# A change to a kernel

A Trainium2 kernel in Tile for eight cores. Each change is traced through the code before it is run; then its result is given, and at the end why.

## The inputs

From the reference program:

~~~python
kernel_name = 'mk_conv_seq_d2_conv_nchw512_2d7994'
~~~

The reference program's inputs, by name, type and shape, before any split over the cores:

~~~text
x: bfloat16 [8, 512, 32, 32]
L0_conv_gn_w: bfloat16 [512]
L0_conv_gn_b: bfloat16 [512]
L0_conv_qkv_w: bfloat16 [1536, 512]
L0_conv_out_w: bfloat16 [512, 512]
L0_conv_out_b: bfloat16 [512]
L1_conv_gn_scale: bfloat16 [512]
L1_conv_gn_bias: bfloat16 [512]
L1_conv_wq: bfloat16 [512, 512]
L1_conv_bq: bfloat16 [512]
L1_conv_wk: bfloat16 [512, 512]
L1_conv_bk: bfloat16 [512]
L1_conv_wv: bfloat16 [512, 512]
L1_conv_bv: bfloat16 [512]
L1_conv_wp: bfloat16 [512, 512]
L1_conv_bp: bfloat16 [512]
~~~

## The kernel

This version passes the check below.

~~~python
import concourse.bass as bass
import concourse.tile as tile
from concourse import mybir
from concourse.libnrt import PhysicalAddress, logical_to_physical_core_id, get_dma_mask_from_physical
BF = mybir.dt.bfloat16
F32 = mybir.dt.float32
I32 = mybir.dt.int32
ET = mybir.EngineType
ACT = mybir.ActivationFunctionType
OP = mybir.AluOpType
AX = mybir.AxisListType
C = 512
N = 1024
SCALE = float(C) ** -0.5
LO, HI = 1e-18, 1e18
def input_shard_spec():
    return {"x": (("core_a", "core_b", "hbm"), None, None, None)}
def kernel(tc, ins, outs):
    nc = tc.nc
    out = outs[0]
    ov = out.rearrange("b (t p) h w -> b p t (h w)", p=128)
    vcopy = nc.vector.tensor_copy
    acopy = nc.scalar.copy
    with tc.sbuf_pool(name="keep", bufs=1) as kp, tc.sbuf_pool(name="ptp", bufs=2) as ptp, \
            tc.sbuf_pool(name="small", bufs=3) as sm, \
            tc.psum_pool(name="psS", bufs=3) as psS, tc.psum_pool(name="psM", bufs=2) as psM, \
            tc.manual_schedule(engines={ET.PE}):
        l0_cm = tc.sbuf_pool(name="l0", bufs=1)
        lp0 = l0_cm.__enter__()
        def mm(dt=F32, n=512):
            return psM.tile([128, n], dt, tag="mm", name="mm")
        def st():
            return psS.tile([128, 2, 512], F32, tag="s", name="s")
        x = lp0.tile([128, 4, N], BF, name="x")
        xv = ins["x"][0].rearrange("(t p) h w -> p t (h w)", p=128)
        prg = lp0.tile([8, 128], BF, name="prg")
        prm = lp0.tile([24, 128], BF, name="prm")
        names = ["L0_conv_gn_w", "L0_conv_gn_b", "L0_conv_out_b", "L1_conv_gn_scale", "L1_conv_gn_bias",
                 "L1_conv_bq", "L1_conv_bv", "L1_conv_bp"]
        def load_row(dst, nm):
            nc.gpsimd.dma_start(out=dst, in_=ins[nm].rearrange("(t p) -> t p", p=128))
        for k in range(2):
            load_row(prg[4 * k:4 * k + 4, :], names[k])
        wT = lp0.tile([128, 3, 4, C], BF, name="wT")
        def load_qkv(t, heads):
            for hd in heads:
                r = hd * 192 + t * 64
                nc.sync.dma_start_transpose(out=wT[:, t, :, hd * 64:hd * 64 + 64], in_=ins["L0_conv_qkv_w"][r:r + 64, :])
        nc.scalar.preload_act_table_set("natural_log_exp_and_others")
        for eng, t in ((nc.sync, 0), (nc.scalar, 1), (nc.sync, 3), (nc.scalar, 2)):
            eng.dma_start(out=x[:, t, :], in_=xv[:, t, :])
        ident = kp.tile([128, 128], BF, name="ident")
        ident_f = kp.tile([128, 128], F32, name="ident_f")
        gmat = kp.tile([128, 8, 16], F32, name="gmat")
        nc.gpsimd.memset(ident_f[:], 1.0)
        nc.gpsimd.affine_select(out=ident_f[:], in_=ident_f[:], compare_op=OP.is_equal, fill=0.0, base=0,
                                pattern=[[-1, 128]], channel_multiplier=1)
        nc.gpsimd.tensor_copy(ident[:], ident_f[:])
        gmat2 = kp.tile([128, 8, 16], F32, name="gmat2")
        nc.gpsimd.memset(gmat[:], 1.0 / 16.0)
        nc.gpsimd.affine_select(out=gmat[:], in_=gmat[:], compare_op=OP.is_ge, fill=0.0, base=0,
                                pattern=[[-16, 8], [0, 16]], channel_multiplier=1)
        nc.gpsimd.affine_select(out=gmat[:], in_=gmat[:], compare_op=OP.is_ge, fill=0.0, base=15,
                                pattern=[[16, 8], [0, 16]], channel_multiplier=-1)
        nc.gpsimd.tensor_scalar(gmat2[:], gmat[:], 0.5, None, OP.mult)
        gm = [g[:].rearrange("p a b -> p (a b)") for g in (gmat, gmat2)]
        for k in range(6):
            load_row(prm[4 * k:4 * k + 4, :], names[k + 2])
        for t, heads in ((1, (0, 1)), (0, (0, 1)), (2, range(4)), (1, (2, 3)), (0, (2, 3)), (2, range(4, 8)),
                         (1, range(4, 8)), (0, range(4, 8))):
            load_qkv(t, heads)
        wq1 = lp0.tile([128, 4, C], BF, name="wq1")
        wk1 = lp0.tile([128, 4, C], BF, name="wk1")
        wv1 = lp0.tile([128, 4, C], BF, name="wv1")
        for tl, nm in ((wq1, "L1_conv_wq"), (wk1, "L1_conv_wk"), (wv1, "L1_conv_wv")):
            nc.sync.dma_start(out=tl[:], in_=ins[nm].rearrange("(t p) c -> p t c", p=128))
        woT = lp0.tile([128, 4, C], BF, name="woT")
        wpT = lp0.tile([128, 4, C], BF, name="wpT")
        for tl, nm in ((woT, "L0_conv_out_w"), (wpT, "L1_conv_wp")):
            nc.sync.dma_start_transpose(out=tl[:], in_=ins[nm][:, :])
        ones = kp.tile([128, 128], F32, name="ones")
        nc.gpsimd.memset(ones[:], 1.0)
        junk = kp.tile([128, N], BF, name="junk")
        def stats_dve(mv, t, src):
            n = src.free_size() // 512
            b6 = sm.tile([128, n, 6], F32, tag=f"b6{n}", name="b6", bufs=4)
            for k in range(n):
                nc.vector.bn_stats(b6[:, k, :], src[:, k * 512:k * 512 + 512])
            nc.vector.bn_aggr(mv[:, 0:2, t], b6[:])
            nc.vector.scalar_tensor_tensor(mv[:, 1, t:t + 1], mv[:, 0, t:t + 1], mv[:, 0, t:t + 1], mv[:, 1, t:t + 1],
                                           OP.mult, OP.add)
        def stats_act(mv, t, src, n):
            nc.scalar.activation(junk[:, 0:n], src, ACT.Identity, scale=1.0 / n, accum_out=mv[:, 0, t:t + 1])
            nc.scalar.activation(junk[:, 0:n], src, ACT.Square, scale=float(n) ** -0.5, accum_out=mv[:, 1, t:t + 1])
        def group_norm(mvs, eps, gw, gb, nm):
            gp = mm()
            for k, mv in enumerate(mvs):
                nc.tensor.matmul(gp[:, 0:8], lhsT=gm[len(mvs) - 1], rhs=mv[:].rearrange("p a b -> p (a b)"),
                                 start=k == 0, stop=k == len(mvs) - 1)
            g = sm.tile([128, 4], F32, name="g" + nm, tag="g")
            m2 = sm.tile([128, 4], F32, name="m2" + nm, tag="m2")
            nc.vector.tensor_copy(g[:], gp[:, 0:4])
            nc.vector.tensor_tensor(m2[:], g[:], gp[:, 0:4], OP.mult)
            var = sm.tile([128, 4], F32, name="var" + nm, tag="var")
            nc.vector.scalar_tensor_tensor(var[:], gp[:, 4:8], eps, m2[:], OP.add, OP.subtract)
            mw = sm.tile([128, 4], F32, name="mw" + nm, tag="mw")
            nc.vector.tensor_tensor(mw[:], g[:], pv[:, gw:gw + 4], OP.mult)
            rs = sm.tile([128, 4], F32, name="rs" + nm, tag="rs")
            nc.vector.tensor_scalar(var[:], var[:], eps, None, OP.max)
            nc.scalar.activation(rs[:], var[:], ACT.Ln)
            nc.scalar.activation(rs[:], rs[:], ACT.Exp, scale=-0.5)
            a = kp.tile([128, 4], F32, name="a" + nm)
            nc.vector.tensor_tensor(mw[:], rs[:], mw[:], OP.mult)
            nc.vector.tensor_tensor(a[:], rs[:], pv[:, gw:gw + 4], OP.mult)
            b = kp.tile([128, 4], F32, name="b" + nm)
            nc.vector.tensor_tensor(b[:], pv[:, gb:gb + 4], mw[:], OP.subtract)
            return a, b
        def normalize(dst, src, a, b, sl):
            for t in range(4):
                if t != 3:
                    nc.vector.tensor_scalar(dst[:, t, sl], src[:, t, sl], a[:, t:t + 1], b[:, t:t + 1], OP.mult, OP.add)
                else:
                    nc.scalar.activation(dst[:, t, sl], src[:, t, sl], ACT.Identity, scale=a[:, t:t + 1], bias=b[:, t:t + 1])
        H = [slice(0, 512), slice(512, 1024)]
        mv0 = kp.tile([128, 2, 4], F32, name="mv0")
        stats_act(mv0, 3, x[:, 3, :], N)
        for t in (0, 1, 2):
            stats_dve(mv0, t, x[:, t, :])
        pv = kp.tile([128, 32], F32, name="pv")
        pvb = kp.tile([128, 32], BF, name="pvb")
        G0W, G0B, O0B, G1W, G1B, BQ, BV, BP = [4 * k for k in range(8)]
        h0 = lp0.tile([128, 4, N], BF, name="h0")
        qT = lp0.tile([128, 4, N], BF, name="qT")
        kT = lp0.tile([128, 4, N], BF, name="kT")
        vA = lp0.tile([128, 8, 8, 65], BF, name="vA")
        nc.gpsimd.memset(vA[:, :, :, 64:65], 1.0)
        oN = lp0.tile([128, 4, 8, 128], BF, name="oN")
        oT = lp0.tile([128, 4, N], BF, name="oT")
        rinv0 = kp.tile([128, 8, 2, 4], F32, name="rinv0")
        def proj_qk(t, p, ih):
            dst = (qT, kT)[t]
            ps = mm()
            for ct in range(4):
                nc.tensor.matmul(ps[:], lhsT=wT[:, t, ct, p * 128:p * 128 + 128], rhs=h0[:, ct, H[ih]],
                                 start=ct == 0, stop=ct == 3)
            vcopy(dst[:, p, H[ih]], ps[:])
        def proj_v(jt, g):
            ps = mm(n=256)
            for ct in range(4):
                nc.tensor.matmul(ps[:], lhsT=h0[:, ct, jt * 128:jt * 128 + 128], rhs=wT[:, 2, ct, g * 256:g * 256 + 256],
                                 start=ct == 0, stop=ct == 3)
            vcopy(vA[:, jt, 4 * g:4 * g + 4, 0:64], ps[:].rearrange("p (h d) -> p h d", h=4))
        pts = {}
        def scores(p, ih, jts):
            if (p, ih) not in pts:
                pts[p, ih] = ptp.tile([128, 2, 8, 512], BF, tag="pt", name="pt")
            pt = pts[p, ih]
            ss = []
            for jt in jts:
                s = st()
                ss.append(s)
                for h in range(2):
                    nc.tensor.matmul(s[:, h, :], lhsT=kT[64 * h:64 * h + 64, p, jt * 128:jt * 128 + 128],
                                     rhs=qT[64 * h:64 * h + 64, p, H[ih]], start=True, stop=True)
            for s, jt in zip(ss, jts):
                nc.scalar.activation(pt[:, :, jt, :], s[:], ACT.Exp, scale=SCALE)
        def attend(p, ih, h):
            pt = pts[p, ih]
            hd = 2 * p + h
            ps = psM.tile([128, 4, 65], F32, tag="mm", name="av")
            for it in range(4):
                for jt in range(8):
                    nc.tensor.matmul(ps[:, it, :], lhsT=pt[:, h, jt, it * 128:it * 128 + 128],
                                     rhs=vA[:, jt, hd, :], start=jt == 0, stop=jt == 7)
            rv = rinv0[:, hd, ih, :]
            nc.vector.reciprocal(rv, ps[:, :, 64])
            nc.vector.tensor_tensor(oN[:, p, ih * 4:ih * 4 + 4, h * 64:h * 64 + 64], ps[:, :, 0:64],
                                    rv.unsqueeze(2).to_broadcast([128, 4, 64]), OP.mult)
        def otrans(p, ih):
            nc.sync.dma_start_transpose(out=oT[:, p, H[ih]].rearrange("c (t i) -> c t i", t=4),
                                        in_=oN[:, p, ih * 4:ih * 4 + 4, :].rearrange("i t c -> i (t c)"))
        def otrans_pe(p, ih):
            tp = psM.tile([128, 4, 128], BF, tag="mm", name="otp")
            for it in range(4):
                nc.tensor.transpose(tp[:, it, :], oN[:, p, ih * 4 + it, :], ident[:])
            vcopy(oT[:, p, H[ih]], tp[:].rearrange("p a b -> p (a b)"))
        A = kp.tile([128, 4, C], BF, name="A")
        BT = kp.tile([128, 4, C], BF, name="BT")
        def fold(dst, cts, l, r):
            ps = st()
            for u, ct in enumerate(cts):
                for o in range(4):
                    nc.tensor.matmul(ps[:, u, :], lhsT=l[:, o, ct * 128:ct * 128 + 128], rhs=r[:, o, :], start=o == 0, stop=o == 3)
            acopy(dst[:, cts[0]:cts[-1] + 1, :], ps[:, 0:len(cts), :])
        def fold_mm(dst, ct, l, r):
            ps = mm()
            for o in range(4):
                nc.tensor.matmul(ps[:], lhsT=l[:, o, ct * 128:ct * 128 + 128], rhs=r[:, o, :], start=o == 0, stop=o == 3)
            vcopy(dst[:, ct, :], ps[:])
        x1 = kp.tile([128, 4, N], BF, name="x1")
        mv1 = [kp.tile([128, 2, 4], F32, name=f"mv1_{k}") for k in range(2)]
        def out_proj(d, ih):
            ps = mm()
            for p in range(4):
                nc.tensor.matmul(ps[:], lhsT=woT[:, p, d * 128:d * 128 + 128], rhs=oT[:, p, H[ih]], start=p == 0, stop=p == 3)
            nc.vector.scalar_tensor_tensor(x1[:, d, H[ih]], ps[:], pv[:, O0B + d:O0B + d + 1], x[:, d, H[ih]], OP.add, OP.add)
            if d < 2 + ih:
                stats_act(mv1[ih], d, x1[:, d, H[ih]], 512)
            else:
                stats_dve(mv1[ih], d, x1[:, d, H[ih]])
        def check_sums():
            r = rinv0[:].rearrange("p a b c -> p (a b c)")
            ge = sm.tile([128, 64], F32, name="ge", bufs=1)
            nc.vector.tensor_scalar(ge[:], r, LO, None, OP.is_ge)
            cnt = sm.tile([128, 1], F32, name="cnt", bufs=1)
            nc.vector.scalar_tensor_tensor(ge[:], r, HI, ge[:], OP.is_le, OP.mult, accum_out=cnt[:])
            ps = mm()
            nc.tensor.matmul(ps[0:1, 0:1], lhsT=cnt[:], rhs=ones[:, 0:1], start=True, stop=True)
            flag = sm.tile([1, 1], I32, name="flag", bufs=1)
            nc.vector.tensor_scalar(flag[:], ps[0:1, 0:1], 8191.5, None, OP.is_lt)
            return flag
        def safe_attention():
            with tc.For_i(0, 4) as p:
                ks = sm.tile([128, N], BF, tag="pr", name="ks", bufs=4)
                vcopy(ks[:], kT[:, bass.ds(p, 1), :].rearrange("c a n -> c (a n)"))
                vs = sm.tile([128, 8, 2, 65], BF, name="vs", bufs=1)
                vcopy(vs[:], vA[:, :, bass.ds(p * 2, 2), :])
                with tc.For_i(0, N, 128) as i0:
                    qs = sm.tile([128, 128], BF, name="qs", bufs=1)
                    vcopy(qs[:], qT[:, bass.ds(p, 1), bass.ds(i0, 128)].rearrange("c a n -> c (a n)"))
                    on = sm.tile([128, 128], BF, name="on", bufs=1)
                    for h in range(2):
                        hs = slice(64 * h, 64 * h + 64)
                        s = st()
                        for u in range(2):
                            nc.tensor.matmul(s[:, u, :], lhsT=qs[hs, :], rhs=ks[hs, H[u]], start=True, stop=True)
                        sf = s[:].rearrange("p a b -> p (a b)")
                        nm = sm.tile([128, 1], F32, tag="nm", name="nm")
                        nc.vector.reduce_max(out=nm[:], in_=sf, axis=AX.X, negate=True)
                        nc.vector.tensor_scalar(nm[:], nm[:], SCALE, None, OP.mult)
                        e = sm.tile([128, N], BF, tag="pr", name="e", bufs=4)
                        nc.scalar.activation(e[:], sf, ACT.Exp, bias=nm[:], scale=SCALE)
                        tp = psM.tile([128, 8, 128], BF, tag="mm", name="etp")
                        for jt in range(8):
                            nc.tensor.transpose(tp[:, jt, :], e[:, jt * 128:jt * 128 + 128], ident[:])
                        eT = sm.tile([128, 8, 128], BF, tag="pr", name="eT", bufs=4)
                        vcopy(eT[:], tp[:])
                        o = mm()
                        for jt in range(8):
                            nc.tensor.matmul(o[:, 0:65], lhsT=eT[:, jt, :], rhs=vs[:, jt, h, :], start=jt == 0, stop=jt == 7)
                        rv = sm.tile([128, 1], F32, tag="rv", name="rv")
                        nc.vector.reciprocal(rv[:], o[:, 64:65])
                        nc.vector.tensor_scalar(on[:, hs], o[:, 0:64], rv[:], None, OP.mult)
                    tp = psM.tile([128, 4, 128], BF, tag="mm", name="otp")
                    nc.tensor.transpose(tp[:, 0, :], on[:], ident[:])
                    vcopy(oT[:, bass.ds(p, 1), bass.ds(i0, 128)].rearrange("c a n -> c (a n)"), tp[:, 0, :])
        bias1 = kp.tile([128, 8], F32, name="bias1")
        def fold_bias():
            ps = mm()
            vcopy(pvb[:], pv[:])
            for ct in range(4):
                for o in range(4):
                    nc.tensor.matmul(ps[:, ct:ct + 1], lhsT=wk1[:, o, ct * 128:ct * 128 + 128],
                                     rhs=pvb[:, BQ + o:BQ + o + 1], start=o == 0, stop=o == 3)
            for ct in range(4):
                for o in range(4):
                    nc.tensor.matmul(ps[:, 4 + ct:5 + ct], lhsT=wpT[:, o, ct * 128:ct * 128 + 128],
                                     rhs=pvb[:, BV + o:BV + o + 1], start=o == 0, stop=o == 3)
            vcopy(bias1[:], ps[:, 0:8])
            nc.vector.tensor_tensor(bias1[:, 4:8], bias1[:, 4:8], pv[:, BP:BP + 4], OP.add)
        def load_params(src, lo, n):
            pps = st()
            prm_f = pps[:].rearrange("p a b -> p (a b)").bitcast(BF)
            nc.tensor.transpose(prm_f[:, 0:n], src[:], ident[0:n, 0:n])
            vcopy(pv[:, lo:lo + n], prm_f[:, 0:n])
        warm = kp.tile([128, 512], BF, name="warm")
        nc.vector.memset(warm[:], 1.0)
        def warm_up(n):
            w = st()
            for _ in range(n):
                nc.tensor.matmul(w[:, 0, :], lhsT=warm[:, 0:128], rhs=warm[:], start=True, stop=True)
        load_params(prg, 0, 8)
        warm_up(6)
        a0, b0 = group_norm([mv0], 1e-5, G0W, G0B, "0")
        for ih in range(2):
            normalize(h0, x, a0, b0, H[ih])
        warm_up(6)
        proj_qk(1, 0, 0)
        proj_qk(0, 0, 0)
        proj_qk(1, 0, 1)
        def U(f, *a):
            return lambda: f(*a)
        def PK(t, p, ih):
            return 1.05, lambda: proj_qk(t, p, ih)
        def PV(jts, g):
            return [(0.53, U(proj_v, jt, g)) for jt in jts]
        def AT(p, ih):
            return [(1.1, U(attend, p, ih, h)) for h in range(2)] + [(0.0, U(otrans, p, ih))]
        fill = {
            (0, 0): [PK(0, 0, 1), (0.1, U(load_params, prm, 8, 24))] + PV(range(8), 0),
            (0, 1): [PK(1, 1, 0), PK(0, 1, 0)] + AT(0, 0) + PV(range(0, 2), 1),
            (1, 0): [PK(1, 1, 1), PK(0, 1, 1)] + AT(0, 1) + PV(range(2, 5), 1),
            (1, 1): [PK(1, 2, 0), PK(0, 2, 0)] + AT(1, 0) + PV(range(5, 8), 1),
            (2, 0): [PK(1, 2, 1), PK(0, 2, 1)] + AT(1, 1),
            (2, 1): [PK(1, 3, 0), PK(0, 3, 0)] + AT(2, 0),
            (3, 0): [PK(1, 3, 1), PK(0, 3, 1)] + AT(2, 1) + [(0.8, fold_bias)],
            (3, 1): [(1.05, U(fold_mm, A, 0, wq1, wk1))] + AT(3, 0),
        }
        for p in range(4):
            for ih in range(2):
                total = sum(c for c, _ in fill[p, ih])
                q = list(fill[p, ih])
                done = 0.0
                for k in range(4):
                    scores(p, ih, (2 * k, 2 * k + 1))
                    while q and (k == 3 or done + q[0][0] / 2 <= total * (k + 1) / 4):
                        c, f = q.pop(0)
                        done += c
                        f()
        fold(A, (1, 2), wq1, wk1)
        attend(3, 1, 0)
        attend(3, 1, 1)
        fold(A, (3,), wq1, wk1)
        flag = check_sums()
        otrans_pe(3, 1)
        unsafe = nc.values_load(flag[:], engines=(ET.PE, ET.DVE, ET.Activation, ET.Pool, ET.SP), min_val=0, max_val=1)
        with tc.If(unsafe > 0):
            safe_attention()
        for ih in range(2):
            for d in range(4):
                out_proj(d, ih)
        fold(BT, (0, 1), wv1, wpT)
        a1, b1 = group_norm(mv1, 1e-6, G1W, G1B, "1")
        h1 = kp.tile([128, 4, N], BF, name="h1")
        for ih in range(2):
            normalize(h1, x1, a1, b1, H[ih])
        fold(BT, (2, 3), wv1, wpT)
        l0_cm.__exit__(None, None, None)
        l1_cm = tc.sbuf_pool(name="l1", bufs=1, reuse_waits="tile")
        lp1 = l1_cm.__enter__()
        x1b = lp1.tile([128, 4, N], BF, name="x1b")
        for t in range(4):
            nc.gpsimd.tensor_scalar(x1b[:, t, :], x1[:, t, :], 1.0, bias1[:, 4 + t:5 + t], OP.mult, OP.add)
        q1 = lp1.tile([128, 4, N], BF, name="q1")
        v1 = lp1.tile([128, 8, C], BF, name="v1")
        y = lp1.tile([128, 4 * N], BF, name="y")
        p1 = ptp.tile([128, 8, N], BF, tag="pt", name="p1")
        land = lp1.tile([128, 7, 4 * N], BF, name="land")
        pr = {}
        def l1_q(ih, ct):
            ps = mm()
            for c in range(4):
                nc.tensor.matmul(ps[:], lhsT=A[:, c, ct * 128:ct * 128 + 128], rhs=h1[:, c, H[ih]], start=c == 0, stop=c == 3)
            nc.vector.tensor_scalar(q1[:, ct, H[ih]], ps[:], bias1[:, ct:ct + 1], SCALE, OP.add, OP.mult)
        def l1_s(it):
            s = st()
            for c in range(4):
                for u in range(2):
                    nc.tensor.matmul(s[:, u, :], lhsT=q1[:, c, it * 128:it * 128 + 128], rhs=h1[:, c, H[u]],
                                     start=c == 0, stop=c == 3)
            sf = s[:].rearrange("p a b -> p (a b)")
            nm = sm.tile([128, 1], F32, tag="nm", name="nm")
            nc.vector.reduce_max(out=nm[:], in_=sf, axis=AX.X, negate=True)
            pr[it] = sm.tile([128, N], BF, tag="pr", name="pr", bufs=4)
            l = sm.tile([128, 1], F32, tag="l", name="l")
            nc.scalar.activation(pr[it][:], sf, ACT.Exp, bias=nm[:], scale=1.0, accum_out=l[:])
            rv = sm.tile([128, 1], F32, tag="rv", name="rv")
            nc.vector.reciprocal(rv[:], l[:])
            nc.vector.tensor_scalar(pr[it][:], pr[it][:], rv[:], None, OP.mult)
        def l1_t(it):
            tp = (psS if it > 3 else psM).tile([128, 8, 128], BF, tag="s" if it > 3 else "mm", name="ptr")
            for jt in range(8):
                nc.tensor.transpose(tp[:, jt, :], pr[it][:, jt * 128:jt * 128 + 128], ident[:])
            (acopy if it in (4, 6) else vcopy)(p1[:, :, it * 128:it * 128 + 128], tp[:])
        def l1_v(jt):
            ps = st()
            for u in range(2):
                for c in range(4):
                    nc.tensor.matmul(ps[:, u, :], lhsT=h1[:, c, (jt + u) * 128:(jt + u) * 128 + 128], rhs=BT[:, c, :],
                                     start=c == 0, stop=c == 3)
            acopy(v1[:, jt:jt + 2, :], ps[:])
        pieces = []
        def l1_out(ct, k, lo, n):
            ps = psM.tile([128, k, n], F32, tag="mm", name="o")
            for u in range(k):
                for jt in range(8):
                    nc.tensor.matmul(ps[:, u, :], lhsT=v1[:, jt, (ct + u) * 128:(ct + u) * 128 + 128],
                                     rhs=p1[:, jt, lo:lo + n], start=jt == 0, stop=jt == 7)
            sl = slice(lo, lo + n)
            at = slice(lo * 4 + ct * n, lo * 4 + (ct + k) * n)
            nc.vector.tensor_tensor(y[:, at].rearrange("p (c n) -> p c n", c=k), ps[:], x1b[:, ct:ct + k, sl], OP.add)
            pieces.append((range(ct, ct + k), sl, at))
        for ct in range(4):
            l1_q(0, ct)
        for f in (U(l1_s, 0), U(l1_v, 0), U(l1_s, 1), U(l1_v, 2), U(l1_t, 0), U(l1_s, 2), U(l1_v, 4), U(l1_t, 1),
                  U(l1_s, 3), U(l1_v, 6), U(l1_t, 2), U(l1_q, 1, 0), U(l1_q, 1, 1), U(l1_q, 1, 2), U(l1_t, 3),
                  U(l1_q, 1, 3), U(l1_out, 0, 1, 0, 512), U(l1_out, 1, 1, 0, 512), U(l1_s, 4), U(l1_s, 5),
                  U(l1_out, 2, 1, 0, 512), U(l1_out, 3, 1, 0, 512), U(l1_t, 4), U(l1_s, 6), U(l1_t, 5), U(l1_s, 7),
                  U(l1_out, 0, 2, 512, 256), U(l1_t, 6), U(l1_out, 2, 1, 512, 256), U(l1_t, 7), U(l1_out, 3, 1, 512, 256),
                  U(l1_out, 0, 2, 768, 256), U(l1_out, 2, 1, 768, 256), U(l1_out, 3, 1, 768, 256)):
            f()
        with tc.collective(replica_groups=[list(range(8))], shared_outs=[land[:]], sems=len(pieces)) as cc:
            for arm in tc.SwitchCoreId([ET.Pool, ET.SP], n=128):
                rank = arm.logical % 8
                root = logical_to_physical_core_id(arm.logical - rank, arm.node_id_4)
                rpa = PhysicalAddress.from_phys(root, node_id=arm.node_id_4)
                if rank == 0:
                    cc.wait_entry_barrier(synchronizes=[land[:]])
                    n = sum(bin(get_dma_mask_from_physical(
                        logical_to_physical_core_id(arm.logical + r, arm.node_id_4), root)).count("1") for r in range(1, 8))
                    for s, (cts, sl, at) in enumerate(pieces):
                        nc.sync.dma_start(out=ov[0, :, cts.start:cts.stop, sl],
                                          in_=y[:, at].rearrange("p (c n) -> p c n", c=len(cts)))
                        cc.wait_inc(cc.sems[s], n, acquire=[land[:, :, at]])
                        w = (at.stop - at.start) // len(cts)
                        for u, c in enumerate(cts):
                            nc.sync.dma_start(out=ov[1:8, :, c, sl].rearrange("b p n -> p b n"),
                                              in_=land[:, :, at.start + u * w:at.start + u * w + w])
                else:
                    mask = get_dma_mask_from_physical(arm.pa.phys, root)
                    for s, (cts, sl, at) in enumerate(pieces):
                        cc.remote_dma(land[:, rank - 1, at], y[:, at], remote_sem=cc.sems[s],
                                      pid=rpa.pnc, routing_id=rpa.rid, dma_engine_mask=mask)
        l1_cm.__exit__(None, None, None)
~~~

## The check

Each version is built for the chip and then run in the instruction-level simulator with its race detector on. The run must end, and the outputs must be finite and agree with the reference within bounds. A version can fail by a data race, a semaphore race, a deadlock, NaN or inf, wrong values, a read of memory that it has not written, or a refusal by the build. The simulator fills memory that was never written with NaN and refuses most reads of bytes that still belong to an earlier tile. Tile gives a tile its slot at its first write; tiles of one tag take their slots in the order in which the code first writes them, while other ready work may be reordered; a deadlock over slots is found when the kernel is built.

## Change 1, to the kernel above

~~~diff
--- before.py
+++ after.py
@@ -81,14 +81,18 @@
         ones = kp.tile([128, 128], F32, name="ones")
         nc.gpsimd.memset(ones[:], 1.0)
         junk = kp.tile([128, N], BF, name="junk")
-        def stats_dve(mv, t, src):
+        def stats_dve(mv, t, src, act=False):
             n = src.free_size() // 512
             b6 = sm.tile([128, n, 6], F32, tag=f"b6{n}", name="b6", bufs=4)
             for k in range(n):
                 nc.vector.bn_stats(b6[:, k, :], src[:, k * 512:k * 512 + 512])
             nc.vector.bn_aggr(mv[:, 0:2, t], b6[:])
-            nc.vector.scalar_tensor_tensor(mv[:, 1, t:t + 1], mv[:, 0, t:t + 1], mv[:, 0, t:t + 1], mv[:, 1, t:t + 1],
-                                           OP.mult, OP.add)
+            if act:
+                nc.scalar.activation(mv[:, 1, t:t + 1], mv[:, 0, t:t + 1], ACT.Identity, scale=mv[:, 0, t:t + 1],
+                                     bias=mv[:, 1, t:t + 1])
+            else:
+                nc.vector.scalar_tensor_tensor(mv[:, 1, t:t + 1], mv[:, 0, t:t + 1], mv[:, 0, t:t + 1], mv[:, 1, t:t + 1],
+                                               OP.mult, OP.add)
         def stats_act(mv, t, src, n):
             nc.scalar.activation(junk[:, 0:n], src, ACT.Identity, scale=1.0 / n, accum_out=mv[:, 0, t:t + 1])
             nc.scalar.activation(junk[:, 0:n], src, ACT.Square, scale=float(n) ** -0.5, accum_out=mv[:, 1, t:t + 1])
@@ -125,7 +129,7 @@
         mv0 = kp.tile([128, 2, 4], F32, name="mv0")
         stats_act(mv0, 3, x[:, 3, :], N)
         for t in (0, 1, 2):
-            stats_dve(mv0, t, x[:, t, :])
+            stats_dve(mv0, t, x[:, t, :], t < 2)
         pv = kp.tile([128, 32], F32, name="pv")
         pvb = kp.tile([128, 32], BF, name="pvb")
         G0W, G0B, O0B, G1W, G1B, BQ, BV, BP = [4 * k for k in range(8)]
@@ -151,19 +155,18 @@
                                  start=ct == 0, stop=ct == 3)
             vcopy(vA[:, jt, 4 * g:4 * g + 4, 0:64], ps[:].rearrange("p (h d) -> p h d", h=4))
         pts = {}
-        def scores(p, ih, jts):
-            if (p, ih) not in pts:
-                pts[p, ih] = ptp.tile([128, 2, 8, 512], BF, tag="pt", name="pt")
-            pt = pts[p, ih]
+        def scores(batch):
             ss = []
-            for jt in jts:
+            for p, ih, jt in batch:
                 s = st()
                 ss.append(s)
                 for h in range(2):
                     nc.tensor.matmul(s[:, h, :], lhsT=kT[64 * h:64 * h + 64, p, jt * 128:jt * 128 + 128],
                                      rhs=qT[64 * h:64 * h + 64, p, H[ih]], start=True, stop=True)
-            for s, jt in zip(ss, jts):
-                nc.scalar.activation(pt[:, :, jt, :], s[:], ACT.Exp, scale=SCALE)
+            for s, (p, ih, jt) in zip(ss, batch):
+                if (p, ih) not in pts:
+                    pts[p, ih] = ptp.tile([128, 2, 8, 512], BF, tag="pt", name="pt")
+                nc.scalar.activation(pts[p, ih][:, :, jt, :], s[:], ACT.Exp, scale=SCALE)
         def attend(p, ih, h):
             pt = pts[p, ih]
             hd = 2 * p + h
@@ -291,32 +294,31 @@
         def U(f, *a):
             return lambda: f(*a)
         def PK(t, p, ih):
-            return 1.05, lambda: proj_qk(t, p, ih)
+            return 1.05, 16 * p + (4 if t else 8) * ih, U(proj_qk, t, p, ih)
         def PV(jts, g):
-            return [(0.53, U(proj_v, jt, g)) for jt in jts]
-        def AT(p, ih):
-            return [(1.1, U(attend, p, ih, h)) for h in range(2)] + [(0.0, U(otrans, p, ih))]
-        fill = {
-            (0, 0): [PK(0, 0, 1), (0.1, U(load_params, prm, 8, 24))] + PV(range(8), 0),
-            (0, 1): [PK(1, 1, 0), PK(0, 1, 0)] + AT(0, 0) + PV(range(0, 2), 1),
-            (1, 0): [PK(1, 1, 1), PK(0, 1, 1)] + AT(0, 1) + PV(range(2, 5), 1),
-            (1, 1): [PK(1, 2, 0), PK(0, 2, 0)] + AT(1, 0) + PV(range(5, 8), 1),
-            (2, 0): [PK(1, 2, 1), PK(0, 2, 1)] + AT(1, 1),
-            (2, 1): [PK(1, 3, 0), PK(0, 3, 0)] + AT(2, 0),
-            (3, 0): [PK(1, 3, 1), PK(0, 3, 1)] + AT(2, 1) + [(0.8, fold_bias)],
-            (3, 1): [(1.05, U(fold_mm, A, 0, wq1, wk1))] + AT(3, 0),
-        }
-        for p in range(4):
-            for ih in range(2):
-                total = sum(c for c, _ in fill[p, ih])
-                q = list(fill[p, ih])
-                done = 0.0
-                for k in range(4):
-                    scores(p, ih, (2 * k, 2 * k + 1))
-                    while q and (k == 3 or done + q[0][0] / 2 <= total * (k + 1) / 4):
-                        c, f = q.pop(0)
-                        done += c
-                        f()
+            return [(0.53, None, U(proj_v, jt, g)) for jt in jts]
+        def AT(p, ih, mid=[]):
+            last = 16 * p + 8 * ih + 16
+            a = [(1.1, last, U(attend, p, ih, h)) for h in range(2)]
+            return a[:1] + mid + a[1:] + [(0.0, None, U(otrans, p, ih))]
+        fill = [PK(0, 0, 1), (0.1, None, U(load_params, prm, 8, 24))] + PV(range(8), 0)
+        fill += [PK(1, 1, 0), PK(0, 1, 0)] + AT(0, 0, [PK(1, 1, 1)]) + [PK(0, 1, 1)] + AT(0, 1) + PV(range(0, 3), 1)
+        fill += [PK(1, 2, 0), PK(0, 2, 0)] + AT(1, 0) + PV(range(3, 4), 1)
+        fill += [PK(1, 2, 1), PK(0, 2, 1)] + AT(1, 1) + PV(range(4, 8), 1)
+        fill += [PK(1, 3, 0), PK(0, 3, 0), PK(1, 3, 1)] + AT(2, 0)
+        fill += [PK(0, 3, 1)] + AT(2, 1) + [(0.8, None, fold_bias), (1.05, None, U(fold_mm, A, 0, wq1, wk1))] + AT(3, 0)
+        total = sum(f[0] for f in fill)
+        tiles = [(p, ih, jt) for p in range(4) for ih in range(2) for jt in range(8)]
+        done, k = 0.0, 0
+        for n in [3] * 20 + [2, 2]:
+            k += n
+            while any(f[1] is not None and f[1] < k for f in fill):
+                done += fill[0][0]
+                fill.pop(0)[2]()
+            scores(tiles[k - n:k])
+            while fill and (k == 64 or done + fill[0][0] / 2 <= total * k / 64):
+                done += fill[0][0]
+                fill.pop(0)[2]()
         fold(A, (1, 2), wq1, wk1)
         attend(3, 1, 0)
         attend(3, 1, 1)
~~~

### Trace

1. The hunks in order.
 - `stats_dve` gains `act`: the last fp32 op on `mv[:, 1, t:t + 1]` becomes a ScalarE Identity.
 - The mv0 loop passes `t < 2`.
 - `scores` takes a batch of (p, ih, jt), fills up to three psS tiles (tag "s"), and creates the pt tile (tag "pt", ptp, bufs=2) in the activation loop.
 - `PK`, `PV` and `AT` gain a deadline field; `AT` gains `mid`.
 - `fill` becomes one list, and the driver loops over `[3] * 20 + [2, 2]` with a forced pop before each batch.

2. The new ScalarE op: `activation(mv[:, 1, t], mv[:, 0, t], ACT.Identity, scale=mv[:, 0, t], bias=mv[:, 1, t])`. The Trainium skill gives ACTIVATE as func(scale * in + bias), with scale and bias allowed as [128,1] pointers, so the result is mean·mean + var, which the DVE op also gives. All operands are fp32 in SBUF with partition 0 as start. Output and bias share one element per partition, with a single element in the free dimension, so no later element could read a changed bias. `bn_aggr` writes both fields on DVE first; the dependence is through mv0 and Tile places the wait. The matmul in `group_norm` reads mv0 afterwards, also tracked. For t = 2 and in `out_proj` the default path remains. Nothing is left unwritten.

3. Names and arithmetic. 20·3 + 2 + 2 = 64 = len(tiles). `fill` entries are triples throughout: PK (1.05, deadline, f), load_params (0.1, None, f), PV, AT, fold_bias, fold_mm. `f[1] is not None` guards the comparison. `mid=[]` is only concatenated, never mutated. The loop variables `k` and `n` are local inside the helpers that use those names. No KeyError arises unless `attend` runs before its first `scores` tile; step 5 tests that.

4. Deadlines. With idx = 2p + ih, tile index is 8·idx + jt. For q, `16p + 8ih` is the first tile of that query half. For k, `16p + 4ih` is tile 16p or 16p+4, where keys 512–1023 are first read. For attend, `8·idx + 16` is the first tile of idx+2, which takes idx's slot of two. The test `f[1] < k` with k the batch end pops exactly when that tile lies inside the batch, before its matmuls are issued. The deadlines match the uses.

5. Could pacing or a forced pop run an attend before all eight tiles of its pt are scored? Cost totals 39.48, or 0.6169 per tile.
 - k=3 (limit 1.85): PK(0,0,1), load_params, one PV; done 1.68. q's second half is thus ready well before tile 8.
 - k=6 (3.70): four PV, 3.80. k=9 (5.55): three PV, 5.39; all eight of group 0 emitted.
 - k=12 (7.40): PK(1,1,0), PK(0,1,0), 7.49.
 - k=15 (9.25): attend(0,0,0) and PK(1,1,1), 9.64. Tiles 0–7 are scored.
 - k=18: deadline 16 < 18 forces attend(0,0,1), 10.74. Tile 16, the first of idx 2, follows.
 - k=21: PK(0,1,1), attend(0,1,0); idx 1 ended at tile 15. k=24: attend(0,1,1), two PV. PK(0,1,1) precedes tile 24.
 - k=27: PV, PK(1,2,0). k=30: PK(0,2,0), attend(1,0,0), idx 2 complete at 24. k=33: deadline 32 forces attend(1,0,1) before tile 32.
 - k=36: PK(1,2,1), PK(0,2,1), ahead of tiles 36 and 40. k=39: attend(1,1,0), idx 3 complete at 32. k=42: deadline 40 forces attend(1,1,1).
 - k=42 and 45 emit the last four PV of group 1. PK(1,3,0) comes at 45; PK(0,3,0) and PK(1,3,1) at 48, ahead of tiles 48 and 52.
 - k=51: deadline 48 forces both attend(2,0) heads; idx 4 completed at 40.
 - k=54: PK(0,3,1), before tile 56. k=57: deadline 56 forces attend(2,1), idx 5 complete at 48.
 - k=60: fold_bias, fold_mm. k=62: attend(3,0,0), idx 6 complete at 56. k=64: the rest drains.
No attend is early and none late.

6. vA coverage. attend(0,·) and attend(1,·) use heads 0–3, group 0, all emitted by k=9. attend(2,·) uses heads 4–5; group 1 is range(0,3), range(3,4), range(4,8) = eight, all in front of AT(2,0). Column 64 is the ones memset. Covered.

7. Does a batch of three with psS bufs=3 lock up? The first s of a batch needs the oldest exp of the previous batch, and the third needs its last exp. PE runs in program order. An exp may wait only for its s matmuls, which are earlier on PE, and for a pt slot. At tile 16 that slot needs attend(0,0,0/1), emitted on PE before batch 15–17 by step 5; the same at 24 (attend(0,1) at k=21, 24, before the batch that ends at 27), 32, 40, 48 and 56. Those attends wait for exps of idx−2, long before. No wait points forward. `load_params(prm)` and `fold` take psS slots too, with readers on DVE or ACT that depend only on earlier PE work.

8. Does moving the pt tile creation change slot order? First writes stay at jt = 0 of each idx, in order; a batch such as 15, 16, 17 writes idx 1's last block and then idx 2's first, two different tiles. attend(0,1) reads idx 1 only after k=21. p1 takes the tag last, with the earlier readers idx 6 and 7 emitted. Every `[:, :, jt, :]` block gets one write.

9. PSUM: psS 3×2 banks plus psM 2×1 = 8, unchanged. PK(1,1,1) between two attends merely takes another "mm" tile, released by its vcopy. Tile orders bank accesses within a tensor.

10. Late readers: load_params(prm) at k=3 precedes fold_bias, which reads BQ, BV, BP, and out_proj. fold_mm writes A[:, 0], followed by folds (1,2) and (3). otrans follows both heads of each (p, ih) in the list; (3,1) is transposed on PE as before. rinv0 is complete before check_sums, and oT before out_proj.

11. Weighing: the riskiest new access is the exp that first writes a reused pt slot while PE is blocked on three full psS slots. It is closed by `f[1] < k` with `last = 16 * p + 8 * ih + 16`, which issues both attends first. No fault was found, so the forecast is a pass.

Verdict before the run: it passes the check (chance of passing: 93 in 100).

### Result

The version passed the check.

## Why change 1 passed

A near version read memory that it had not written, or went out of bounds:

~~~text
concourse.bass_interp.WorkerFailure: Worker process crashed during simulation: 1 (exit code 1), 2 (exit code 1), 3 (exit code 1), 4 (exit code 1), 5 (exit code 1), 6 (exit code 1), 7 (exit code 1), 8 (exit code 1)
Worker 1 raised RuntimeError: Attempt to read data for sbuf tensor kT_201 (id: 29) accessed memory that's uninitialized
(The other workers' errors are in this exception's `raised`, and on stderr.)
~~~

From that version to this one:

~~~diff
--- before.py
+++ after.py
@@ -295,28 +295,29 @@
             return lambda: f(*a)
         def PK(t, p, ih):
-            return 1.05, lambda: proj_qk(t, p, ih)
+            return 1.05, 16 * p + (4 if t else 8) * ih, U(proj_qk, t, p, ih)
         def PV(jts, g):
-            return [(0.53, U(proj_v, jt, g)) for jt in jts]
-        def AT(p, ih):
-            return [(1.1, U(attend, p, ih, h)) for h in range(2)] + [(0.0, U(otrans, p, ih))]
-        def FA(ct):
-            return 1.05, lambda: fold_mm(A, ct, wq1, wk1)
-        fill = [PK(0, 0, 1), (0.1, U(load_params, prm, 8, 24))] + PV(range(8), 0)
-        fill += [PK(1, 1, 0), PK(0, 1, 0)] + AT(0, 0)
-        fill += [PK(1, 1, 1), PK(0, 1, 1)] + AT(0, 1) + PV(range(0, 2), 1)
-        fill += [PK(1, 2, 0), PK(0, 2, 0)] + AT(1, 0) + PV(range(2, 4), 1)
+            return [(0.53, None, U(proj_v, jt, g)) for jt in jts]
+        def AT(p, ih, mid=[]):
+            last = 16 * p + 8 * ih + 16
+            a = [(1.1, last, U(attend, p, ih, h)) for h in range(2)]
+            return a[:1] + mid + a[1:] + [(0.0, None, U(otrans, p, ih))]
+        fill = [PK(0, 0, 1), (0.1, None, U(load_params, prm, 8, 24))] + PV(range(8), 0)
+        fill += [PK(1, 1, 0), PK(0, 1, 0)] + AT(0, 0, [PK(1, 1, 1)]) + [PK(0, 1, 1)] + AT(0, 1) + PV(range(0, 3), 1)
+        fill += [PK(1, 2, 0), PK(0, 2, 0)] + AT(1, 0) + PV(range(3, 4), 1)
         fill += [PK(1, 2, 1), PK(0, 2, 1)] + AT(1, 1) + PV(range(4, 8), 1)
-        fill += [PK(1, 3, 0), PK(0, 3, 0)] + AT(2, 0)
-        fill += [PK(1, 3, 1), PK(0, 3, 1)] + AT(2, 1) + [(0.8, fold_bias), FA(0)] + AT(3, 0)
-        total = sum(c for c, _ in fill)
+        fill += [PK(1, 3, 0), PK(0, 3, 0), PK(1, 3, 1)] + AT(2, 0)
+        fill += [PK(0, 3, 1)] + AT(2, 1) + [(0.8, None, fold_bias), (1.05, None, U(fold_mm, A, 0, wq1, wk1))] + AT(3, 0)
+        total = sum(f[0] for f in fill)
         tiles = [(p, ih, jt) for p in range(4) for ih in range(2) for jt in range(8)]
         done, k = 0.0, 0
         for n in [3] * 20 + [2, 2]:
-            scores(tiles[k:k + n])
             k += n
+            while any(f[1] is not None and f[1] < k for f in fill):
+                done += fill[0][0]
+                fill.pop(0)[2]()
+            scores(tiles[k - n:k])
             while fill and (k == 64 or done + fill[0][0] / 2 <= total * k / 64):
-                c, f = fill.pop(0)
-                done += c
-                f()
+                done += fill[0][0]
+                fill.pop(0)[2]()
         fold(A, (1, 2), wq1, wk1)
         attend(3, 1, 0)
~~~

The place easiest to break is a key half projected too late: `scores` for tile 16p+4 reads `kT[..., p, 512:640]`, written only by `proj_qk(1, p, 1)`. The rule, from the message and the check, is that the simulator refuses a matmul's read of SBUF that was never written. PE is under `tc.manual_schedule`, so its code order decides.

The near version's queue recounts to the same total, 39.48. It put `PK(1, 3, 1)` behind `AT(2, 0)`: cost before it 31.13, midpoint 31.655, limit after k=51 31.46. It stayed queued while the next batch scored tiles 51, 52 and 53, and tile 52 is (3, 0, 4). The message names only `kT`; by the recount, tile 52 makes the first read of `kT` ahead of its write. No earlier key half is late in that recount.

Here two things prevent it. `[PK(1, 3, 0), PK(0, 3, 0), PK(1, 3, 1)] + AT(2, 0)` has it out at k=48 (midpoint 29.455, limit 29.61). Behind that, `f[1] < k` with deadline 52 would force it before the batch ending at 54. Either alone covers this half by recount (each alone not run). The forced pops that really fire are attends only; each takes out the last readers of a `pt` slot before the slot's next tile is scored.

On a chip. No chip run of this version is shown, and a pass in the simulator leaves that open.

The trace in hindsight. The forecast was right. Step 5 decided it, with step 4: the deadlines match the first reads, and the queue walked by hand puts `PK(1,3,1)` at k=48, ahead of tile 52, where the near version was late. The total 39.48, the limits, the pops at each k, 64 tiles and eight PSUM banks all recount. Step 11 named the `pt` slot as riskiest; the near run broke at `kT`, which step 5 had also closed. The pass settles the doubts about the slot cycle, the ScalarE Identity in `stats_dve` and vA coverage, for the simulator.

To carry over. When fixed groups of filler work become one cost-paced queue, compute for each producer the batch after which it is emitted and compare that with the first batch that reads its output, including key halves first read mid-group.
